# A change to a kernel

A Trainium2 kernel in Tile for eight cores. Each change is traced through the code before it is run; then its result is given, and at the end why.

## The inputs

From the reference program:

~~~python
kernel_name = 'mk_vit_tower_d1_tok_img768_r4_1944f4'
~~~

The reference program's inputs, by name, type and shape, before any split over the cores:

~~~text
x: bfloat16 [32, 3, 96, 96]
L0_tok_ln1_g: bfloat16 [768]
L0_tok_ln1_b: bfloat16 [768]
L0_tok_Wl: bfloat16 [768, 192]
L0_tok_bl: bfloat16 [192]
L0_tok_ln2_g: bfloat16 [192]
L0_tok_ln2_b: bfloat16 [192]
L0_attn_W_qkv: bfloat16 [192, 576]
L0_attn_b_qkv: bfloat16 [576]
L0_attn_W_out: bfloat16 [192, 192]
L0_attn_b_out: bfloat16 [192]
L0_ffn_w_router: bfloat16 [192, 8]
L0_ffn_wi: bfloat16 [8, 192, 768]
L0_ffn_wo: bfloat16 [8, 768, 192]
~~~

## The kernel

This version passes the check below.

~~~python
import ml_dtypes
import numpy as np
from concourse import mybir
from concourse.libnrt import PhysicalAddress, get_dma_mask_from_physical, logical_to_physical_core_id
BF = mybir.dt.bfloat16
F32 = mybir.dt.float32
ACT = mybir.ActivationFunctionType
ALU = mybir.AluOpType
AX = mybir.AxisListType
EPS = 1e-5
NEG = -30000.0
def input_shard_spec():
    return {"x": (("core_a", "core_b", "hbm"), None, None, None)}
class Consts:
    def __init__(self):
        self.cols, self.at, self.n = [], {}, 0
    def add(self, name, a):
        full = np.zeros((128, a.shape[1]), np.float32)
        full[: a.shape[0]] = a
        self.at[name] = (self.n, a.shape[0], a.shape[1])
        self.n += a.shape[1]
        self.cols.append(full)
    def array(self):
        return np.concatenate(self.cols, axis=1)
def make_consts():
    c = Consts()
    c.add("ident", np.eye(128))
    a = np.zeros((100, 36))
    pos = np.zeros((100, 72))
    for i in range(2):
        for q in range(36):
            a[64 * i + q, q + 1 :] = NEG
            pos[64 * i + q, 36 * i + q] = 1
    c.add("aneg", a)
    c.add("aneg3", np.concatenate([np.tile(a, (1, 3)), np.zeros((100, 20))], axis=1))
    c.add("pos", pos)
    sel = np.zeros((24, 8, 128))
    for g in range(8):
        for j in range(3):
            sel[3 * g + j, g, 36 * j : 36 * j + 36] = -1
    c.add("sel", sel.reshape(24, 1024))
    o = np.zeros((108, 2, 128))
    for p in range(108):
        j = p // 36
        for par in range(2):
            o[p, par, 48 * par + 16 * j : 48 * par + 16 * j + 16] = 1
    c.add("oblk", o.reshape(108, 256))
    c.add("tri", np.triu(np.ones((72, 72))))
    c.add("trs", np.triu(np.ones((72, 72)), 1))
    c.add("ones", np.ones((128, 96)))
    c.add("iota", np.tile(np.repeat(np.arange(1, 46) - 64, 8), (72, 1)))
    c.add("mark", np.concatenate([-64 * np.eye(72), np.zeros((72, 56))], axis=1))
    return c
def kernel(tc, ins, outs):
    nc = tc.nc
    out = outs[0]
    C = make_consts()
    cdram = nc.inline_tensor(C.array().astype(ml_dtypes.bfloat16), "cbf")
    km = np.zeros((128, 3), np.float32)
    for p in range(112):
        if p % 64 < 48:
            km[p, (p % 64) // 16] = 0.25
    fdram = nc.inline_tensor(np.concatenate([np.eye(128, dtype=np.float32), km], axis=1), "cf32")
    V, A, G, T, SP = nc.vector, nc.scalar, nc.gpsimd, nc.tensor, nc.sync
    with (
        tc.sbuf_pool(name="w", bufs=1) as wp,
        tc.psum_pool(name="ps", bufs=1) as pp,
    ):
        nbank = [0]
        def bank(i, shape, dt=F32):
            nbank[0] += 1
            return pp.tile(shape, dt, tag=f"b{i}", name=f"ps{nbank[0]}")
        def sb(shape, dt, name):
            return wp.tile(shape, dt, name=name)
        E = mybir.EngineType
        region = tc.manual_schedule(engines={E.PE, E.Activation, E.DVE, E.Pool})
        region.__enter__()
        xt = sb([112, 43, 96], BF, "xt")
        wg = sb([112, 8, 194], BF, "wg")
        fil = sb([128, 512], BF, "fil")
        selt = sb([16, 80], BF, "selt")
        V.memset(selt[:], 0.0)
        V.memset(fil[:].bitcast(F32), 0.0)
        V.memset(xt[32:64, 0:24].bitcast(F32), 0.0)
        V.memset(wg[32:64].bitcast(F32), 0.0)
        def warm(b, n, cols=512):
            f = bank(b, [128, 512])
            for _ in range(n):
                T.matmul(f[:, 0:cols], fil[:, 0:128], fil[:, 0:cols], start=True, stop=True)
        x = ins["x"]
        Wl = ins["L0_tok_Wl"]
        wl = sb([48, 16, 192], BF, "wl")
        gb = sb([16, 2, 48], BF, "gb")
        wl_src = Wl[:, :].rearrange("(p k c) e -> c p k e", c=3, k=16)
        xv = x[:, :, :, :].rearrange("b c (hp p1) w -> c p1 b hp w", p1=16)
        def ldx(eng, c, b):
            eng.dma_start(out=xt[16 * c : 16 * c + 16, 6 * b : 6 * b + 6, :], in_=xv[c, :, b])
        def ldw(eng, c):
            eng.dma_start(out=wl[16 * c : 16 * c + 16], in_=wl_src[c])
        A.preload_act_table_set("natural_log_exp_and_others")
        G.dma_start(out=gb[:, 0], in_=ins["L0_tok_ln1_g"][:].rearrange("(p k) -> p k", p=16))
        G.affine_select(
            out=selt[:],
            in_=selt[:],
            compare_op=ALU.not_equal,
            fill=1.0,
            base=32,
            pattern=[[-1, 80]],
            channel_multiplier=1,
        )
        G.dma_start(out=gb[:, 1], in_=ins["L0_tok_ln1_b"][:].rearrange("(p k) -> p k", p=16))
        for c in range(3):
            ldw(SP, c)
        ldx(G, 0, 0)
        ldx(G, 1, 0)
        for c, b in ((2, 0), (2, 1), (0, 1), (2, 2), (0, 2), (0, 3), (2, 3)):
            ldx(SP, c, b)
        for c, b in ((1, 1), (1, 2), (1, 3)):
            ldx(G, c, b)
        bl = sb([1, 192], BF, "bl")
        g2 = sb([72, 192], BF, "g2")
        b2 = sb([72, 192], BF, "b2")
        G.dma_start(out=bl[:], in_=ins["L0_tok_bl"][:].rearrange("(o d) -> o d", o=1))
        cb = sb([128, C.n], BF, "cb")
        wr = sb([96, 2, 8], BF, "wr")
        cf = sb([128, 131], F32, "cf")
        wq = sb([97, 2, 576], BF, "wq")
        wo_ = sb([97, 2, 192], BF, "wout")
        SP.dma_start(out=wr[:], in_=ins["L0_ffn_w_router"][:, :].rearrange("(k p) c -> p k c", k=2))
        SP.dma_start(out=wo_[0:96], in_=ins["L0_attn_W_out"][:, :].rearrange("(k p) c -> p k c", k=2))
        SP.dma_start(out=cb[:, 0:128], in_=cdram[:, 0:128])
        SP.dma_start(out=wq[0:96], in_=ins["L0_attn_W_qkv"][:, :].rearrange("(k p) c -> p k c", k=2))
        SP.dma_start(out=cb[:, 128:], in_=cdram[:, 128:])
        SP.dma_start(out=cf[:], in_=fdram[:, :])
        G.dma_start(out=g2[:], in_=ins["L0_tok_ln2_g"][:].partition_broadcast(72))
        G.dma_start(out=wo_[96:97, 1, :], in_=ins["L0_attn_b_out"][:].rearrange("(o d) -> o d", o=1))
        G.dma_start(out=b2[:], in_=ins["L0_tok_ln2_b"][:].partition_broadcast(72))
        G.dma_start(out=wq[96:97, 1, :], in_=ins["L0_attn_b_qkv"][:].rearrange("(o d) -> o d", o=1))
        wia = sb([128, 8, 768], BF, "wia")
        wib = sb([128, 8, 384], BF, "wib")
        wo = sb([128, 8, 2, 3, 192], BF, "wo")
        wi_src = ins["L0_ffn_wi"]
        for e in range(0, 8, 4):
            SP.dma_start(out=wia[:, e : e + 4], in_=wi_src[e : e + 4, 0:128, :].rearrange("e p f -> p e f"))
        for k in range(2):
            SP.dma_start(
                out=wib[64 * k : 64 * k + 64],
                in_=wi_src[:, 128:192, 384 * k : 384 * k + 384].rearrange("e p f -> p e f"),
            )
        for e0, e1 in ((0, 4), (4, 8)):
            SP.dma_start(
                out=wo[:, e0:e1].rearrange("p e k s d -> p (e k) (s d)"),
                in_=ins["L0_ffn_wo"][e0:e1, :, :].rearrange("e (k p s) d -> p (e k) (s d)", k=2, s=3),
            )
        def K(name):
            o, r, n = C.at[name]
            return cb[0:r, o : o + n]
        ident = K("ident")
        aneg, aneg3, pos = K("aneg"), K("aneg3"), K("pos")
        sel = K("sel").rearrange("p (g m) -> p g m", g=8)
        oblk = K("oblk").rearrange("p (a b) -> p a b", a=2)
        def wide(name):
            o = C.at[name][0]
            return cb[0:72, o : o + 128]
        tri, trs, mark, o72 = wide("tri"), wide("trs"), wide("mark"), wide("ones")
        iota = K("iota").rearrange("p (c e) -> p c e", e=8)
        identf = cf[:, 0:128]
        kmask = cf[0:128, 128:131]
        eps = sb([128, 1], F32, "eps")
        V.memset(eps[:], EPS)
        on = sb([112, 96], BF, "on")
        V.memset(on[:], 1.0)
        V.memset(wg[0:48, :, 192:193], 1.0)
        V.memset(wg[64:112, :, 192:193], 1.0)
        xnT = sb([97, 2, 144], BF, "xnT")
        aT = sb([97, 2, 256], BF, "aT")
        xz = sb([97, 2, 3, 4, 128], BF, "xz")
        vblk = [sb([108, 2, 2, 2, 128], BF, f"vblk{pr}") for pr in range(2)]
        kb = [sb([128, 4, 128], BF, f"kb{hh}") for hh in range(2)]
        wqk = sb([97, 2, 2, 2, 128], BF, "wqk")
        wkm = sb([97, 2, 512], BF, "wkm")
        eo = sb([128, 4, 192], BF, "eo")
        ht = sb([128, 8, 6, 64], BF, "ht")
        every = sb([72, 7, 2, 192], BF, "every")
        def sm(name, shape, dt=F32):
            return wp.tile(shape, dt, name=name)
        def rstd_of(name, var_ap, shape):
            ln, r = sm(name + "l", shape), sm(name + "r", shape)
            A.activation(ln[:], var_ap, ACT.Ln, bias=eps[0:72])
            A.activation(r[:], ln[:], ACT.Exp, scale=-0.5)
            return r
        A.copy(
            xz[:].rearrange("p c j i m -> p (c j i m)").bitcast(F32).rearrange("p (a b) -> p a b", b=256),
            fil[0:97].bitcast(F32).unsqueeze(1).to_broadcast([97, 6, 256]),
        )
        A.copy(
            xt[:, 24:43].rearrange("p (o r) k -> p o (r k)", o=1).bitcast(F32),
            fil[0:112, 0:32].bitcast(F32)[:, 0:1].unsqueeze(2).to_broadcast([112, 1, 912]),
        )
        V.memset(wqk[:].bitcast(F32), 0.0)
        V.memset(wkm[:].bitcast(F32), 0.0)
        warm(7, 5)
        gp = bank(0, [48, 16])
        gq = bank(4, [48, 16])
        gbk = gb[:].rearrange("p g (k c) -> p g k c", c=3)
        def spread(dst, which):
            for c in range(3):
                T.matmul(dst[:], selt[:, 32 - 16 * c : 80 - 16 * c], gbk[:, which, :, c], start=(c == 0), stop=(c == 2))
        gs = sb([48, 16], F32, "gs")
        b1s = sb([48, 16], BF, "b1s")
        spread(gp, 0)
        V.tensor_copy(gs[:], gp[:])
        warm(7, 2)
        spread(gq, 1)
        warm(7, 1)
        for k in range(8):
            if k == 2:
                V.tensor_copy(b1s[:], gq[:])
            for s in range(2):
                o = wg[64 * s : 64 * s + 48, k, 0:192]
                i, g = wl[:, 8 * s + k], gs[:, 8 * s + k : 8 * s + k + 1]
                who = "VAVVAVVVAVVAVVAV"[2 * k + s]
                if who == "V":
                    V.tensor_scalar(o, i, g, None, ALU.mult)
                else:
                    A.activation(o, i, ACT.Copy, scale=g)
        Bp, cp_ = bank(1, [72, 192]), bank(3, [72, 192])
        for k in range(16):
            T.matmul(Bp[:], b1s[:, k : k + 1].to_broadcast([48, 72]), wl[:, k], start=(k == 0), stop=False)
        for k in range(8):
            T.matmul(cp_[:], on[:, 0:72], wg[:, k, 0:192], start=(k == 0), stop=(k == 7))
        for r0, r1_ in ((0, 12), (12, 24)):
            V.tensor_copy(xt[64:112, r0:r1_, 0:88], xt[0:48, r0:r1_, 8:96])
        xw = xt[:].rearrange("p r (w k) -> p (r w) k", k=16)
        yb = [bank(i, [128, 193]) for i in (2, 6)]
        y = [b[0:72] for b in yb]
        e2b = bank(0, [128, 2])
        e2 = e2b[0:72]
        xq = [sb([112, 640], BF, f"xq{t}") for t in range(2)]
        for t in range(2):
            G.memset(xq[t][:, 576:640].bitcast(F32), 0.0)
        def sq_of(t):
            A.activation(
                xq[t][:, 0:576].rearrange("p (k w) -> p w k", k=8), xw[:, t:144:2, 0:8], ACT.Square
            )
        sq_of(0)
        woc = sb([97, 2, 192], BF, "woc")
        wnm = sb([97, 2], F32, "wnm")
        def y_of(t, ks):
            for k in ks:
                T.matmul(yb[t][:], xw[:, t:256:2, k], wg[:, k, 0:193], start=(k == 0), stop=(k == 7))
        def e2_of(t):
            for k in range(8):
                T.matmul(
                    e2b[:, t : t + 1], xq[t][:, 72 * k : 72 * k + 128], on[:, 0:1], start=(k == 0), stop=(k == 7)
                )
        def per_t(name, shape, dt=F32):
            return [sb(shape, dt, f"{name}{t}") for t in range(2)]
        nmu, msq, var = per_t("nmu", [72, 1]), per_t("msq", [72, 1]), per_t("var", [72, 1])
        z, yy, u, h, hc = (per_t(n, [72, 192]) for n in ("z", "yy", "u", "h", "hc"))
        lnt, r1, r2, r3w = per_t("lnt", [72, 3]), per_t("r1", [72, 1]), per_t("r2", [72, 1]), per_t("r3w", [72, 96], BF)
        st3, mv3 = per_t("st3", [72, 6]), per_t("mv3", [72, 2])
        def nmu_of(t):
            V.tensor_scalar(nmu[t][:], y[t][:, 192:193], -1.0 / 768, None, ALU.mult)
        def msq_of(t):
            V.scalar_tensor_tensor(msq[t][:], y[t][:, 192:193], -1.0 / 768, nmu[t][:], ALU.mult, ALU.mult)
        def mom(t):
            nmu_of(t)
            msq_of(t)
        def var_of(t):
            V.scalar_tensor_tensor(var[t][:], e2[:, t : t + 1], 1.0 / 768, msq[t][:], ALU.mult, ALU.subtract)
            A.activation(lnt[t][:, 0:1], var[t][:], ACT.Ln, bias=eps[0:72])
            A.activation(r1[t][:], lnt[t][:, 0:1], ACT.Exp, scale=-0.5)
        junk = sb([72, 192], F32, "junk")
        cs = sb([72, 192], F32, "cs")
        ys, nm, v2 = per_t("ys", [72, 1]), per_t("nm", [72, 1]), per_t("v2", [72, 1])
        def nm_of(t):
            V.tensor_scalar(nm[t][:], ys[t][:], -1.0 / 192, None, ALU.mult)
        def z_of(t):
            V.scalar_tensor_tensor(z[t][:], cs[:], nmu[t][:], y[t][:, 0:192], ALU.mult, ALU.add)
        def yy_of(t):
            V.scalar_tensor_tensor(yy[t][:], z[t][:], r1[t][:], Bp[:], ALU.mult, ALU.add, accum_out=ys[t][:])
        def ln2(t):
            A.activation(junk[:], yy[t][:], ACT.Square, bias=nm[t][:], accum_out=v2[t][:])
            A.activation(lnt[t][:, 1:2], v2[t][:], ACT.Ln, scale=1.0 / 192, bias=eps[0:72])
            A.activation(r2[t][:], lnt[t][:, 1:2], ACT.Exp, scale=-0.5)
        def u_of(t):
            V.scalar_tensor_tensor(u[t][:], yy[t][:], nm[t][:], g2[:], ALU.add, ALU.mult)
        def h_of(t):
            V.scalar_tensor_tensor(h[t][:], u[t][:], r2[t][:], b2[:], ALU.mult, ALU.add)
        def ln3(t):
            V.bn_stats(st3[t][:], h[t][:])
        def hc_of(t):
            V.tensor_scalar(hc[t][:], h[t][:], mv3[t][:, 0:1], None, ALU.subtract)
        def qk_weights(kc):
            r = 96 + kc
            src = wq[0:r, kc, 288:384].rearrange("p (a j c) -> p a j c", a=2, j=3)
            for a in range(2):
                dst = wkm[0:r, kc, 64 * a : 64 * a + 432].rearrange("p (j x) -> p j x", x=144)[:, :, 0:16]
                G.tensor_copy(dst, src[:, a])
            for qk in range(2):
                src = wq[0:r, kc, 192 * qk : 192 * qk + 192].rearrange("p (h a c) -> p h a c", h=2, a=2)
                dst = wqk[0:r, kc, qk].rearrange("p h (a c) -> p h a c", a=2)[:, :, :, 0:48]
                G.tensor_copy(dst, src)
        wrs = bank(5, [96, 8])
        woT = bank(4, [96, 2, 2, 98], BF)
        wrc = sb([96, 2, 8], F32, "wrc")
        wrp = sb([96, 2, 17], BF, "wrp")
        woTs = sb([96, 2, 2, 98], BF, "woTs")
        wrss = sb([96, 8], F32, "wrss")
        rawh = sb([8, 2, 72], F32, "rawh")
        rawp = sb([8, 2, 2, 128], BF, "rawp")
        wrf = sb([97, 2, 9], F32, "wrf")
        wrx = sb([97, 2, 17], F32, "wrx")
        wor = sb([97, 2, 2, 9], BF, "wor")
        G.memset(xnT[96:97, 1, :], 1.0)
        G.memset(wrp[:, :, 16:17], -1.0)
        y_of(0, range(8))
        e2_of(0)
        T.matmul(Bp[:], on[0:1, 0:72], bl[:], start=False, stop=True)
        y_of(1, range(8))
        A.copy(cs[:], cp_[:])
        qk_weights(0)
        qk_weights(1)
        sq_of(1)
        mom(0)
        var_of(0)
        z_of(0)
        e2_of(1)
        mom(1)
        yy_of(0)
        var_of(1)
        z_of(1)
        nm_of(0)
        ln2(0)
        u_of(0)
        yy_of(1)
        nm_of(1)
        for kc in range(2):
            T.matmul(wrs[:], on[0:96, 0:96], wr[:, kc], start=(kc == 0), stop=(kc == 1))
        for dh in range(2):
            for kc in range(2):
                r = 96 + kc
                T.transpose(woT[:, dh, kc, 0:r], wo_[0:r, kc, 96 * dh : 96 * dh + 96], ident[0:r, 0:r])
        ln2(1)
        A.copy(wrss[:], wrs[:])
        u_of(1)
        G.tensor_scalar(wrss[:], wrss[:], 1.0 / 192, None, ALU.mult)
        G.tensor_tensor(
            out=wrc[:], in0=wr[:], in1=wrss[:].unsqueeze(1).to_broadcast([96, 2, 8]), op=ALU.subtract
        )
        G.tensor_copy(wrp[:, :, 0:8], wrc[:])
        G.tensor_tensor(out=wrp[:, :, 8:16], in0=wrc[:], in1=wrp[:, :, 0:8], op=ALU.subtract)
        A.copy(woTs[:, :, 0, 0:96], woT[:, :, 0, 0:96])
        A.copy(woTs[:, :, 1, 0:97], woT[:, :, 1, 0:97])
        for hh in range(2):
            G.memset(kb[hh][:].bitcast(F32), 0.0)
        warm(7, 8)
        h_of(0)
        ln3(0)
        h_of(1)
        V.bn_aggr(mv3[0][:], st3[0][:])
        ln3(1)
        hc_of(0)
        V.bn_aggr(mv3[1][:], st3[1][:])
        hc_of(1)
        for t in range(2):
            A.activation(lnt[t][:, 2:3], mv3[t][:, 1:2], ACT.Ln, bias=eps[0:72])
            A.activation(r3w[t][:], lnt[t][:, 2:3].to_broadcast([72, 96]), ACT.Exp, scale=-0.5)
        S = [[bank(((1, 2), (7, 3))[hh][par], [100, 2, 3, 36]) for par in range(2)] for hh in range(1)]
        def s_mask(hh):
            for par in range(2):
                T.matmul(
                    S[hh][par][:].rearrange("p t j k -> p (t j) k"),
                    ident[0:100, 0:100],
                    aneg.unsqueeze(1).to_broadcast([100, 6, 36]),
                    start=True,
                    stop=True,
                )
        warm(7, 3)
        opb = [bank((5, 4)[t], [128, 488]) for t in range(2)]
        for t in range(2):
            T.matmul(opb[t][:], fil[:, 0:128], fil[:, 0:488], start=True, stop=True)
        s_mask(0)
        warm(7, 1)
        htp = [bank((0, 6)[t], [96, 2, 72]) for t in range(2)]
        r3p = bank(3, [96, 2, 72])
        hT = per_t("hT", [96, 2, 72])
        op = [o[0:72, 0:192] for o in opb]
        rhp = [o[0:8, 192:264] for o in opb]
        def op_h(t):
            T.matmul(op[t], ident[0:72, 0:72], hcp[t][:, 0], start=True, stop=False, skip_group_check=True)
            T.matmul(op[t], ident[0:72, 0:72], hcp[t][:, 1], start=False, stop=True, skip_group_check=True)
        def to_T(t):
            for kc in range(2):
                T.transpose(htp[t][:, kc], hc[t][:, 96 * kc : 96 * kc + 96], identf[0:72, 0:72])
        def to_r3(t):
            T.matmul(r3p[:, t], r3w[t][:], ident[0:72, 0:72], start=True, stop=True)
        def to_xnT(t):
            V.tensor_tensor(
                out=xnT[0:96, :, t::2],
                in0=hT[t][:],
                in1=r3p[:, t].unsqueeze(1).to_broadcast([96, 2, 72]),
                op=ALU.mult,
            )
        def raw_h(t):
            for kc in range(2):
                T.matmul(rhp[t], wrc[:, kc], hT[t][:, kc], start=(kc == 0), stop=(kc == 1))
        for t in range(2):
            to_T(t)
        for t in range(2):
            A.copy(hT[t][:], htp[t][:])
        for t in range(2):
            to_r3(t)
        hcp = per_t("hcp", [72, 2, 192], BF)
        for t in range(2):
            G.tensor_copy(hcp[t][:, 0], hc[t][:])
            G.tensor_tensor(out=hcp[t][:, 1], in0=hc[t][:], in1=hcp[t][:, 0], op=ALU.subtract)
        wrr = bank(7, [97, 2, 17])
        for kc in range(2):
            r = 96 + kc
            for dh in range(2):
                T.matmul(
                    wrr[0:r, kc], woTs[:, dh, kc, 0:r], wrp[:, dh], start=(dh == 0), stop=(dh == 1)
                )
        for t in range(2):
            to_xnT(t)
        A.copy(wrx[0:96, 0], wrr[0:96, 0])
        A.copy(wrx[0:97, 1], wrr[0:97, 1])
        raw_h(0)
        raw_h(1)
        for j in range(3):
            G.memset(xz[96:97, 1, j, :, 36 * j : 36 * j + 36], 1.0)
        for j in range(3):
            G.tensor_copy(
                xz[0:96, :, j, :, 36 * j : 36 * j + 36],
                xnT[0:96].rearrange("p c (i q) -> p c i q", i=4),
            )
        for kc in range(2):
            r = 96 + kc
            G.tensor_scalar(wnm[0:r, kc : kc + 1], wrx[0:r, kc, 16:17], 1.0 / 192, None, ALU.mult)
            G.tensor_tensor(out=wrf[0:r, kc, 0:8], in0=wrx[0:r, kc, 0:8], in1=wrx[0:r, kc, 8:16], op=ALU.add)
            G.tensor_scalar(wrf[0:r, kc, 8:9], wrx[0:r, kc, 16:17], -1.0 / 192, None, ALU.mult)
            G.tensor_copy(wor[0:r, kc, 0], wrf[0:r, kc])
            G.tensor_tensor(out=wor[0:r, kc, 1], in0=wrf[0:r, kc], in1=wor[0:r, kc, 0], op=ALU.subtract)
        qs = [sb([128, 144], BF, f"qs{hh}") for hh in range(2)]
        kp, kq = bank(7, [128, 144]), bank(6, [128, 3, 144])
        qp = [bank((3, 0)[hh], [128, 144]) for hh in range(2)]
        xnr = [xnT[0 : 96 + kc, kc] for kc in range(2)]
        def proj(dst, w):
            for kc in range(2):
                T.matmul(dst, w(kc, 96 + kc), xnr[kc], start=(kc == 0), stop=(kc == 1))
        proj(kp[:], lambda kc, r: wqk[0:r, kc, 1, 0])
        V.tensor_tensor(
            out=kb[0][:, :, 0:108].rearrange("p i (j k) -> p i j k", j=3),
            in0=kp[:].rearrange("p (i k) -> p i k", i=4).unsqueeze(2).to_broadcast([128, 4, 3, 36]),
            in1=kmask.unsqueeze(1).unsqueeze(3).to_broadcast([128, 4, 3, 36]),
            op=ALU.mult,
        )
        proj(qp[0][:], lambda kc, r: wqk[0:r, kc, 0, 0])
        A.copy(qs[0][:], qp[0][:])
        for j in range(3):
            proj(kq[:, j], lambda kc, r: wkm[0:r, kc, 128 * j : 128 * j + 128])
        A.activation(
            kb[1][:, :, 0:108].rearrange("p i (j k) -> p i j k", j=3),
            kq[:].rearrange("p j (i k) -> p i j k", i=4),
            ACT.Copy,
            scale=0.25,
        )
        for kc in range(2):
            r = 96 + kc
            A.activation(woc[0:r, kc], wo_[0:r, kc], ACT.Identity, bias=wnm[0:r, kc : kc + 1])
        proj(qp[1][:], lambda kc, r: wqk[0:r, kc, 0, 1])
        V.tensor_copy(qs[1][:], qp[1][:])
        mx = sb([100, 2, 2, 2, 3], BF, "mx")
        for t in range(2):
            A.copy(rawh[:, t], rhp[t])
        for pr in range(2):
            G.memset(vblk[pr][:].bitcast(F32), 0.0)
        for hh in range(2):
            G.memset(aT[:, hh, 144:256].bitcast(F32), 0.0)
        G.memset(aT[96:97, 1, 0:144], 1.0)
        G.memset(rawp[:].bitcast(F32), 0.0)
        G.tensor_copy(rawp[:, 0, :, 0:72], rawh[:])
        G.tensor_tensor(out=rawp[:, 1, :, 0:72], in0=rawh[:], in1=rawp[:, 0, :, 0:72], op=ALU.subtract)
        def s_of(hh):
            for im in range(4):
                for par in range(2):
                    t, i, b = im // 2, im % 2, 64 * par
                    T.matmul(
                        S[hh][par][64 * i : 64 * i + 36, t],
                        qs[hh][b : b + 48, 36 * im : 36 * im + 36],
                        kb[hh][b : b + 48, im, 0:108],
                        start=False,
                        stop=True,
                        skip_group_check=True,
                    )
            for par in range(2):
                V.tensor_reduce(mx[:, par, :, hh], S[hh][par][:], AX.X, ALU.max)
        s_of(0)
        S.append([bank((7, 3)[par], [100, 2, 3, 36]) for par in range(2)])
        s_mask(1)
        s_of(1)
        st_ = [bank((0, 6)[par], [128, 2, 4, 36]) for par in range(2)]
        for par in range(2):
            T.matmul(
                st_[par][:].rearrange("p h (t i) q -> p (h t) (i q)", t=2),
                aneg3,
                pos.unsqueeze(1).to_broadcast([100, 4, 72]),
                start=True,
                stop=True,
            )
        for hh in range(2):
            for im in range(4):
                for par in range(2):
                    b = 64 * par
                    T.matmul(
                        st_[par][:, hh, im],
                        kb[hh][b : b + 48, im],
                        qs[hh][b : b + 48, 36 * im : 36 * im + 36],
                        start=False,
                        stop=True,
                        skip_group_check=True,
                    )
        vps = [bank((1, 2)[pr], [128, 2, 4, 3, 16]) for pr in range(2)]
        def v_of(im):
            for j in range(3):
                for kc in range(2):
                    r = 96 + kc
                    T.matmul(
                        vps[im // 2][:, im % 2, :, j],
                        xz[0:r, kc, j, im],
                        wq[0:r, kc, 384:576].rearrange("p (g j d) -> p g j d", g=4, j=3)[:, :, j],
                        start=(kc == 0),
                        stop=(kc == 1),
                    )
        def v_out(pr, engs):
            for par, eng in enumerate(engs):
                base = vblk[pr][:].rearrange("p i h a c -> p (i h) (a c)")
                eng(
                    base[:, :, 176 * par : 176 * par + 48],
                    vps[pr][0:108].rearrange("p i (h a) j d -> p (i h) a (j d)", h=2)[:, :, par],
                )
        v_of(0)
        mxT = sb([24, 128], BF, "mxT")
        tp = bank(7, [24, 100], BF)
        T.transpose(tp[:], mx[:].rearrange("p a t h j -> p (a t h j)"), ident[0:100, 0:100])
        V.tensor_copy(mxT[:, 0:100], tp[:])
        v_of(1)
        v_out(0, (V.tensor_copy, V.tensor_copy))
        op_h(0)
        pT = [sb([128, 2, 4, 36], BF, f"pT{par}") for par in range(2)]
        mxi = mxT[:].rearrange("p (i q) -> p i q", i=2)[:, :, 0:36]
        for par in range(2):
            for hh in range(2):
                for t in range(2):
                    T.matmul(
                        st_[par][:, hh, 2 * t : 2 * t + 2],
                        sel[:, 4 * par + 2 * t + hh],
                        mxi,
                        start=False,
                        stop=True,
                        skip_group_check=True,
                    )
        v_of(2)
        v_of(3)
        for hh in range(2):
            for par in range(2):
                A.activation(pT[par][:, hh], st_[par][:, hh], ACT.Exp)
        v_out(1, (V.tensor_copy, V.tensor_copy))
        dn = [bank((3, 7)[hh], [128, 144]) for hh in range(2)]
        av = [bank((1, 2)[hh], [128, 144]) for hh in range(2)]
        ld, rd = per_t("ld", [96, 144]), per_t("rd", [96, 144])
        for hh in range(2):
            for par in range(2):
                T.matmul(
                    dn[hh][:],
                    oblk[:, par],
                    pT[par][0:108, hh].rearrange("p i q -> p (i q)"),
                    start=(par == 0),
                    stop=(par == 1),
                )
            A.activation(ld[hh][:], dn[hh][0:96], ACT.Ln)
        warm(6, 1)
        for hh in range(2):
            A.activation(rd[hh][:], ld[hh][:], ACT.Exp, scale=-1.0)
        for hh in range(2):
            for im in range(4):
                for par in range(2):
                    T.matmul(
                        av[hh][:, 36 * im : 36 * im + 36],
                        vblk[im // 2][:, im % 2, hh, par],
                        pT[par][0:108, hh, im],
                        start=(par == 0),
                        stop=(par == 1),
                    )
        for hh in range(2):
            V.tensor_tensor(out=aT[0:96, hh, 0:144], in0=av[hh][0:96], in1=rd[hh][:], op=ALU.mult)
        op_h(1)
        rawb = bank(0, [128, 2, 9])
        raw = rawb[0:72]
        for pt in range(2):
            for t in range(2):
                T.matmul(
                    rawb[:, t, 0:8],
                    rawp[:, pt, t],
                    ident[0:8, 0:8],
                    start=(t == 0 and pt == 0),
                    stop=True,
                    skip_group_check=True,
                )
        def logit(hh):
            r = 96 + hh
            for t in range(2):
                for pt in range(2):
                    T.matmul(
                        rawb[:, t],
                        aT[0:r, hh, t::2],
                        wor[0:r, hh, pt],
                        start=False,
                        stop=True,
                        skip_group_check=True,
                    )
        def oproj(hh):
            r = 96 + hh
            for t in range(2):
                T.matmul(
                    opb[t][:, 0:192], aT[0:r, hh, t::2], woc[0:r, hh], start=False, stop=True, skip_group_check=True
                )
        for hh in range(2):
            logit(hh)
        for hh in range(2):
            oproj(hh)
        warm(7, 1)
        xn2 = per_t("xn2", [72, 192], BF)
        top = sb([72, 2, 8], F32, "top")
        M = sb([72, 2, 2, 8], BF, "M")
        var4 = sm("var4", [72, 2])
        for t in range(2):
            V.max(top[:, t], raw[:, t, 0:8])
        V.tensor_tensor(
            out=M[:],
            in0=raw[:, :, 0:8].unsqueeze(2).to_broadcast([72, 2, 2, 8]),
            in1=top[:, :, 0:2].unsqueeze(3).to_broadcast([72, 2, 2, 8]),
            op=ALU.is_equal,
        )
        ex, dl = sb([72, 2, 8], F32, "ex"), sb([72, 2, 8], F32, "dl")
        den, rden, gr = sm("den", [72, 2]), sm("rden", [72, 2]), sm("gr", [72, 2])
        mean = per_t("mean", [72, 1])
        V.tensor_tensor(
            out=dl[:], in0=raw[:, :, 0:8], in1=top[:, :, 0:1].to_broadcast([72, 2, 8]), op=ALU.subtract
        )
        for t in range(2):
            V.tensor_tensor(out=mean[t][:], in0=raw[:, t, 8:9], in1=mv3[t][:, 0:1], op=ALU.add)
        for t in range(2):
            A.copy(xn2[t][:], op[t])
        sqj = per_t("sqj", [72, 192])
        for t in range(2):
            A.activation(sqj[t][:], op[t], ACT.Square, scale=192.0**-0.5, accum_out=var4[:, t : t + 1])
        r4 = rstd_of("r4", var4[:], [72, 2])
        pbb = bank(3, [128, 2, 2, 8])
        pb = pbb[0:72]
        T.matmul(
            pbb[:].rearrange("p t k e -> p t (k e)"),
            tri,
            M[:, 0].rearrange("p k e -> p (k e)").unsqueeze(1).to_broadcast([72, 2, 16]),
            start=True,
            stop=True,
        )
        T.matmul(pbb[:, 0], trs, M[:, 1], start=False, stop=True, skip_group_check=True)
        T.matmul(pbb[:, 1], tri, M[:, 1], start=False, stop=True, skip_group_check=True)
        for t in range(2):
            T.matmul(
                pbb[:, :, 1],
                o72,
                M[:, t, 0].unsqueeze(1).to_broadcast([72, 2, 8]),
                start=False,
                stop=True,
                skip_group_check=True,
            )
        T.matmul(pbb[:], mark, M[:].rearrange("p t k e -> p (t k e)"), start=False, stop=True, skip_group_check=True)
        warm(7, 3)
        D = per_t("D", [72, 45, 8], BF)
        De = per_t("De", [72, 8, 64], BF)
        for t in range(2):
            G.memset(De[t][:].bitcast(F32), 0.0)
        G.memset(ht[:].bitcast(F32), 0.0)
        G.memset(every[:].bitcast(F32), 0.0)
        pf = sb([72, 2, 8], BF, "pf")
        V.tensor_reduce(pf[:], pb.rearrange("p t k e -> p t e k"), AX.X, ALU.min)
        def slots(t):
            V.tensor_tensor(
                out=D[t][:],
                in0=iota,
                in1=pf[:, t].unsqueeze(1).to_broadcast([72, 45, 8]),
                op=ALU.is_equal,
            )
        slots(0)
        slots(1)
        for t in range(2):
            G.tensor_copy(De[t][:, :, 0:45], D[t][:].rearrange("p c e -> p e c"))
        V.tensor_tensor(out=dl[:], in0=dl[:], in1=r4[:].unsqueeze(2).to_broadcast([72, 2, 8]), op=ALU.mult)
        ein = [sb([128, 8, 45], BF, f"ein{kc}") for kc in range(2)]
        eps_ = [bank((2, 6)[kc], [128, 45, 8]) for kc in range(2)]
        for t in range(2):
            T.matmul(eps_[0][:], xn2[t][:, 0:128], D[t][:], start=(t == 0), stop=(t == 1))
        for t in range(2):
            T.matmul(eps_[1][:], xn2[t][:, 64:192], D[t][:], start=(t == 0), stop=(t == 1))
        def ein_out(eng, e0, e1):
            eng(ein[0][:, e0:e1], eps_[0][:].rearrange("p c e -> p e c")[:, e0:e1])
        ein_out(A.copy, 0, 1)
        ein_out(A.copy, 1, 3)
        ein_out(A.copy, 3, 8)
        A.activation(ex[:], dl[:], ACT.Exp)
        def ein1_out(k, eng):
            eng(ein[1][64 * k : 64 * k + 64], eps_[1][64:128].rearrange("p c e -> p e c"))
        ein1_out(0, V.tensor_copy)
        ein1_out(1, A.copy)
        V.tensor_reduce(den[:], ex[:], AX.X, ALU.add)
        V.reciprocal(rden[:], den[:])
        G.tensor_tensor(out=gr[:], in0=rden[:], in1=r4[:], op=ALU.mult)
        gate = sb([72, 2, 8], BF, "gate")
        G.tensor_tensor(out=gate[:], in0=ex[:], in1=gr[:].unsqueeze(2).to_broadcast([72, 2, 8]), op=ALU.mult)
        groups = ((0, 2, 1, 3), (2, 5, 7, 2), (5, 8, 0, 6))
        hp = []
        for e0, e1, b0, b1 in groups:
            hp.append([bank(b, [128, e1 - e0, 3, 45]) for b in (b0, b1)])
        def first(g, k, ea, eb):
            e0 = groups[g][0]
            for e, s in ((e, s) for e in range(ea, eb) for s in range(3)):
                T.matmul(
                    hp[g][k][:, e - e0, s],
                    wia[:, e, 384 * k + s : 384 * k + 384 : 3],
                    ein[0][:, e],
                    start=(e == e0 and s == 0),
                    stop=False,
                    skip_group_check=True,
                )
        for e in range(2):
            for k in range(2):
                first(0, k, e, e + 1)
        for g, k in ((1, 0), (1, 1), (2, 0)):
            first(g, k, *groups[g][0:2])
        cT = sb([128, 2, 4, 72], BF, "cT")
        gs_ = sb([128, 4], F32, "gs_")
        cpT = [opb[t][:, 192:480].rearrange("p (r n) -> p r n", r=4) for t in range(2)]
        gp_ = opb[0][:, 480:488].rearrange("p (r j) -> p r j", j=2)
        for t in range(2):
            for pr in range(4):
                dp = De[t][:, 2 * pr : 2 * pr + 2].rearrange("p e c -> p (e c)")
                T.matmul(cpT[t][:, pr], dp, ident[0:72, 0:72], start=False, stop=True, skip_group_check=True)
        first(2, 1, *groups[2][0:2])
        for t in range(2):
            for pr in range(4):
                dp = De[t][:, 2 * pr : 2 * pr + 2].rearrange("p e c -> p (e c)")
                T.matmul(
                    gp_[:, pr], dp, gate[:, t, 2 * pr : 2 * pr + 2], start=False, stop=True, skip_group_check=True
                )
        for j in range(2):
            V.tensor_copy(gs_[64 * j : 64 * j + 64, :], gp_[64 * j : 64 * j + 64, :, j])
        for (e0, e1, _, _), hg in zip(groups, hp):
            for e in range(e0, e1):
                for s in range(3):
                    for k in range(2):
                        r = slice(64 * k, 64 * k + 64)
                        T.matmul(
                            hg[k][:, e - e0, s],
                            wib[r, e, s::3],
                            ein[1][r, e],
                            start=False,
                            stop=True,
                            skip_group_check=True,
                        )
            A.activation(ht[:, e0:e1, 0:3, 0:45], hg[0][:], ACT.Relu)
            V.tensor_scalar(ht[:, e0:e1, 3:6, 0:45], hg[1][:], 0.0, None, ALU.max)
        for t in range(2):
            A.copy(cT[:, t], cpT[t])
        zps = [bank((1, 3, 7, 2)[pr], [128, 192]) for pr in range(4)]
        for pr in range(4):
            for f in range(6):
                k, s = f // 3, f % 3
                for j in range(2):
                    T.matmul(
                        zps[pr][64 * j : 64 * j + 64],
                        ht[:, 2 * pr + j, f],
                        wo[:, 2 * pr + j, k, s],
                        start=(f == 0),
                        stop=(f == 5),
                        skip_group_check=True,
                    )
            if pr % 2:
                A.activation(eo[:, pr], zps[pr][:], ACT.Copy, scale=gs_[:, pr : pr + 1])
            else:
                V.tensor_scalar(eo[:, pr], zps[pr][:], gs_[:, pr : pr + 1], None, ALU.mult)
        res = sb([72, 2, 192], BF, "res")
        for pr in range(4):
            for t in range(2):
                T.matmul(op[t], cT[:, t, pr], eo[:, pr], start=False, stop=True, skip_group_check=True)
        V.tensor_scalar(res[:, 0], op[0], mean[0][:], None, ALU.add)
        A.activation(res[:, 1], op[1], ACT.Identity, bias=mean[1][:])
        region.__exit__(None, None, None)
        with tc.collective(replica_groups=[list(range(8))], shared_outs=[every[:]], sems=1) as cc:
            for arm in tc.SwitchCoreId([mybir.EngineType.Pool], n=128):
                rank = arm.logical % 8
                total = 0
                if rank == 0:
                    cc.wait_entry_barrier(synchronizes=[every[:]])
                    for r in range(1, 8):
                        src = logical_to_physical_core_id(arm.logical - rank + r)
                        total += bin(get_dma_mask_from_physical(src, arm.pa.phys)).count("1")
                    cc.wait_inc(cc.sems[0], total, acquire=[every[:]])
                else:
                    dst = PhysicalAddress.from_phys(logical_to_physical_core_id(arm.logical - rank))
                    cc.remote_dma(
                        every[:, rank - 1],
                        res[:],
                        remote_sem=cc.sems[0],
                        pid=dst.pnc,
                        routing_id=dst.rid,
                        dma_engine_mask=get_dma_mask_from_physical(arm.pa.phys, dst.phys),
                    )
        ov = out[:, :, :].rearrange("(r i) n d -> r (i n d)", r=8).rearrange("r (p f) -> p r f", p=72)
        SP.dma_start(out=ov[:, 0], in_=res[:].rearrange("p t d -> p (t d)"))
        SP.dma_start(out=ov[:, 1:8], in_=every[:].rearrange("p r t d -> p r (t d)"))
~~~

## The check

Each version is built for the chip and then run in the instruction-level simulator with its race detector on. The run must end, and the outputs must be finite and agree with the reference within bounds. A version can fail by a data race, a semaphore race, a deadlock, NaN or inf, wrong values, a read of memory that it has not written, or a refusal by the build. The simulator fills memory that was never written with NaN and refuses most reads of bytes that still belong to an earlier tile. Tile gives a tile its slot at its first write; tiles of one tag take their slots in the order in which the code first writes them, while other ready work may be reordered; a deadlock over slots is found when the kernel is built. The race detector takes semaphore waits and drains, with what follows from them, as order. Queue order serves between TensorE's matmuls and transposes, except in the row-tile case below; on another engine it does not order a compute instruction's write after an earlier compute instruction's read, whatever the distance. It also counts as data races, when nothing orders them, two engines on one PSUM bank and 32-partition quadrant, reads included; two matmuls from different row tiles of one tiling mode into one bank and quadrant; and two Pool instructions in which different Q7 cores both read or both write the same 16 partitions, the cores being counted from each operand's start partition. A wait on an engine's compute instruction covers its earlier compute instructions. Most reads of SBUF or PSUM bytes last written under another tensor's name are refused, padding included.

## Change 1, to the kernel above

~~~diff
--- before.py
+++ after.py
@@ -227,8 +227,10 @@
         Bp, cp_ = bank(1, [72, 192]), bank(3, [72, 192])
         for k in range(16):
             T.matmul(Bp[:], b1s[:, k : k + 1].to_broadcast([48, 72]), wl[:, k], start=(k == 0), stop=False)
-        for k in range(8):
-            T.matmul(cp_[:], on[:, 0:72], wg[:, k, 0:192], start=(k == 0), stop=(k == 7))
+        def colsum(ks):
+            for k in ks:
+                T.matmul(cp_[:], on[:, 0:72], wg[:, k, 0:192], start=(k == 0), stop=(k == 7))
+        colsum(range(6))
         for r0, r1_ in ((0, 12), (12, 24)):
             V.tensor_copy(xt[64:112, r0:r1_, 0:88], xt[0:48, r0:r1_, 8:96])
         xw = xt[:].rearrange("p r (w k) -> p (r w) k", k=16)
@@ -316,17 +318,28 @@
         G.memset(xnT[96:97, 1, :], 1.0)
         G.memset(wrp[:, :, 16:17], -1.0)
         y_of(0, range(8))
+        colsum(range(6, 8))
         e2_of(0)
+        y_of(1, range(8))
         T.matmul(Bp[:], on[0:1, 0:72], bl[:], start=False, stop=True)
-        y_of(1, range(8))
+        sq_of(1)
+        e2_of(1)
         A.copy(cs[:], cp_[:])
         qk_weights(0)
+        for hh in range(2):
+            G.memset(kb[hh][:].bitcast(F32), 0.0)
+        for pr in range(2):
+            G.memset(vblk[pr][:].bitcast(F32), 0.0)
+        for j in range(3):
+            G.memset(xz[96:97, 1, j, :, 36 * j : 36 * j + 36], 1.0)
+        for hh in range(2):
+            G.memset(aT[:, hh, 144:256].bitcast(F32), 0.0)
+        G.memset(aT[96:97, 1, 0:144], 1.0)
+        G.memset(rawp[:].bitcast(F32), 0.0)
         qk_weights(1)
-        sq_of(1)
         mom(0)
         var_of(0)
         z_of(0)
-        e2_of(1)
         mom(1)
         yy_of(0)
         var_of(1)
@@ -353,8 +366,6 @@
         G.tensor_tensor(out=wrp[:, :, 8:16], in0=wrc[:], in1=wrp[:, :, 0:8], op=ALU.subtract)
         A.copy(woTs[:, :, 0, 0:96], woT[:, :, 0, 0:96])
         A.copy(woTs[:, :, 1, 0:97], woT[:, :, 1, 0:97])
-        for hh in range(2):
-            G.memset(kb[hh][:].bitcast(F32), 0.0)
         warm(7, 8)
         h_of(0)
         ln3(0)
@@ -382,7 +393,6 @@
         for t in range(2):
             T.matmul(opb[t][:], fil[:, 0:128], fil[:, 0:488], start=True, stop=True)
         s_mask(0)
-        warm(7, 1)
         htp = [bank((0, 6)[t], [96, 2, 72]) for t in range(2)]
         r3p = bank(3, [96, 2, 72])
         hT = per_t("hT", [96, 2, 72])
@@ -429,8 +439,6 @@
         A.copy(wrx[0:97, 1], wrr[0:97, 1])
         raw_h(0)
         raw_h(1)
-        for j in range(3):
-            G.memset(xz[96:97, 1, j, :, 36 * j : 36 * j + 36], 1.0)
         for j in range(3):
             G.tensor_copy(
                 xz[0:96, :, j, :, 36 * j : 36 * j + 36],
@@ -467,20 +475,14 @@
             ACT.Copy,
             scale=0.25,
         )
+        proj(qp[1][:], lambda kc, r: wqk[0:r, kc, 0, 1])
+        V.tensor_copy(qs[1][:], qp[1][:])
+        mx = sb([100, 2, 2, 2, 3], BF, "mx")
+        for t in range(2):
+            A.copy(rawh[:, t], rhp[t])
         for kc in range(2):
             r = 96 + kc
             A.activation(woc[0:r, kc], wo_[0:r, kc], ACT.Identity, bias=wnm[0:r, kc : kc + 1])
-        proj(qp[1][:], lambda kc, r: wqk[0:r, kc, 0, 1])
-        V.tensor_copy(qs[1][:], qp[1][:])
-        mx = sb([100, 2, 2, 2, 3], BF, "mx")
-        for t in range(2):
-            A.copy(rawh[:, t], rhp[t])
-        for pr in range(2):
-            G.memset(vblk[pr][:].bitcast(F32), 0.0)
-        for hh in range(2):
-            G.memset(aT[:, hh, 144:256].bitcast(F32), 0.0)
-        G.memset(aT[96:97, 1, 0:144], 1.0)
-        G.memset(rawp[:].bitcast(F32), 0.0)
         G.tensor_copy(rawp[:, 0, :, 0:72], rawh[:])
         G.tensor_tensor(out=rawp[:, 1, :, 0:72], in0=rawh[:], in1=rawp[:, 0, :, 0:72], op=ALU.subtract)
         def s_of(hh):
@@ -581,7 +583,7 @@
                     stop=(par == 1),
                 )
             A.activation(ld[hh][:], dn[hh][0:96], ACT.Ln)
-        warm(6, 1)
+        warm(6, 2)
         for hh in range(2):
             A.activation(rd[hh][:], ld[hh][:], ACT.Exp, scale=-1.0)
         for hh in range(2):
~~~

### Trace

1. Hunks in order.
- `cp_` (tag b3, [72,192]) is now summed by `colsum(range(6))`, with `colsum(range(6, 8))` after `y_of(0, ...)`.
- `y_of(1)` precedes the closing `Bp` matmul. `sq_of(1)` and `e2_of(1)` move ahead of `A.copy(cs[:], cp_[:])`.
- Pool memsets of `kb`, `vblk`, `xz` row 96, `aT` and `rawp` move between `qk_weights(0)` and `qk_weights(1)`; their old sites go.
- One `warm(7, 1)` is dropped, and `warm(6, 1)` becomes `warm(6, 2)`.
- The `woc` activations go below `proj(qp[1])`, `qs[1]`, `mx` and `rawh`.

2. Does the split sum keep its accumulation? Trips k=0..5 run first, with start only at k=0; k=6 and 7 follow, with stop at k=7. `start=(k == 0)` is therefore issued once. Between the halves TensorE writes `yb` (banks 2, then 6 later). The Trainium skill says that a first-matmul flag clears only the bank holding its own output, so bank 3 keeps its bits. k=6 and 7 add, and the result is the same eight terms.

3. Can tag b3 deadlock on its slot? After `cp_`, the next b3 tile in code order is `r3p = bank(3, ...)`, first written in `to_r3`. `colsum(range(6, 8))` and `A.copy(cs[:], cp_[:])` both come before it, so no `cp_` access follows its successor's first write.

4. `Bp` (b1): its sixteen products open at k=0, and `on[0:1, 0:72], bl[:]` closes the group with start=False. Moving `y_of(1)` ahead touches bank 6 only. `Bp` is first read in `yy_of(0)`, further down. Its value is unchanged.

5. Does the early `e2_of(1)` destroy column 0 before `var_of(0)` reads it? Both columns lie in bank 0. `e2_of(0)` finishes k=0..7 in `e2b[:, 0:1]`. `e2_of(1)` at k=0 clears the bits of the bank but writes only `e2b[:, 1:2]`; cleared bits leave the data in place. No matmul adds to column 0 afterwards, so `var_of(0)` reads the finished sum. The bank is also busy with TensorE alone until then, and the DVE read follows it through a Tile dependency.

6. Could PE and Activation wait on each other? PE order: y0, the last two column sums, e2(0), y1, Bp close, e2(1). Activation order: sq(0), sq(1), `cs`. e2(1) waits for sq(1), which needs only `xt` and its `xq[1]` tile; `cs` waits for the column sums, issued before e2(1). No edge points back. `xq[1][:, 576:640]` is still zeroed by Pool in the earlier loop, so the 128-wide slice at k=7 (504..631) is written.

7. Are the early memsets still before their data?
- `kb[0]` data come from the DVE multiply after `proj(kp...)`, and `kb[1]` from a later activation.
- `vblk` data come from `v_out`.
- `aT[0:96, hh, 0:144]` comes after `rd`; bytes 144:256 are disjoint from it.
- `rawp` copies follow `rawh`.
- `xz` row 96 follows the early `A.copy` that zeroes `xz`, a cross-engine write-after-write that Tile tracks; later Pool copies touch `xz[0:96]`.

Each tile has its own name in `wp`, so no slot is shared and the space total does not change.

8. Do neighbouring Pool writes use different Q7 cores on one location? By start partition, `xz[96:97]` and `aT[96:97]` use core 0, while `vblk` and `aT[:, hh, 144:256]` reach partition 96 with core 6. The same 16 partitions, then. The bytes differ: `vblk`, `xz` and `aT` are separate tiles, and `aT` columns 144:256 and 0:144 do not meet. `qk_weights(1)` writes `wkm` and `wqk`, separate again. The detector looks at partitions without bytes, so with no Pool wait this would matter, but then `xnT[96:97]` (core 0) followed by `wkm[0:97]` (core 6) would already have been counted in the version that passes. A small doubt stays.

9. Overlapping Pool writes are only `rawp` memset then `rawp` copy: eight partitions from 0, core 0 both times.

10. Warm-ups: dropping `warm(7, 1)` leaves bank 7 to go from `warm(7, 3)` to `wrr`. `warm(6, 2)` writes its tile after the Exp reads of `st_[1]`; its next owner is `eps_[1]`. Nothing reads either filler.

11. `woc` after `rawh`: `wnm` is written by Pool earlier, and `woc` is first read in `oproj`. `rawh` reads `rhp` before `op_h` restarts banks 5 and 4. `mx` is defined before `s_of`.

12. Forecast: no fault found. The riskiest new access is `e2_of(1)` ahead of the column 0 read, closed by its output `e2b[:, t : t + 1]` and retained data. The remaining doubt is the Pool core rule in step 8.

Verdict before the run: it passes the check (chance of passing: 88 in 100).

### Result

The version passed the check.

## Why change 1 passed

A near version read memory that it had not written, or went out of bounds:

~~~text
concourse.bass_interp.WorkerFailure: Worker process crashed during simulation: 1 (exit code 1), 2 (exit code 1), 3 (exit code 1), 4 (exit code 1), 5 (exit code 1), 6 (exit code 1), 7 (exit code 1), 8 (exit code 1)
Worker 1 raised RuntimeError: Attempt to read data for sbuf tensor xq1_252 (id: 40) accessed memory that's uninitialized
(The other workers' errors are in this exception's `raised`, and on stderr.)
~~~

From that version to this one:

~~~diff
--- before.py
+++ after.py
@@ -323,6 +323,6 @@
         y_of(1, range(8))
         T.matmul(Bp[:], on[0:1, 0:72], bl[:], start=False, stop=True)
+        sq_of(1)
         e2_of(1)
-        sq_of(1)
         A.copy(cs[:], cp_[:])
         qk_weights(0)
~~~

`e2_of(1)` was most easily broken by its new early position. It reads `xq[1][:, 72 * k : 72 * k + 128]` for k=0..7, columns 0 to 631. `G.memset(xq[t][:, 576:640].bitcast(F32), 0.0)` fills only the tail; columns 0 to 575 come only from the Square in `sq_of(1)`. The line that keeps the read right is `sq_of(1)`, printed directly before `e2_of(1)`. Tile orders a read after writes that precede it in the code, so PE waits for Activation.

The near version differs only in swapping these two lines. There the read came first in the code, with no earlier write of columns 0 to 575 to wait for. Its message names `xq1_252` as uninitialized in SBUF, which fits the k=0 read of columns 0 to 127. The kernel before the change also printed `sq_of(1)` ahead of `e2_of(1)`.

The other risk closes too. The k=0 start of `e2_of(1)` clears bank 0's bits and not its data, by the PSUM page, so column 0 of `e2b` survives for `var_of(0)`. The split sum keeps one start, at k=0, and writes to other banks do not touch bank 3's bits.

On a chip. No chip run of this version is shown, and a pass in the simulator leaves that open.

The trace in hindsight. Step 6 decided it: "e2(1) waits for sq(1)", with the slice 504..631 at k=7, which recounts correctly; step 5 closed column 0.

Step 9 is false as worded: "Overlapping Pool writes are only `rawp` memset then `rawp` copy". `De[t]` is also zeroed by `G.memset` and then written by `G.tensor_copy` over columns 0:45. Both start at partition 0, so the cores agree, and the change does not touch them.

Two smaller slips change nothing. Step 7 calls 144:256 of `aT` bytes, but these are bf16 columns. Step 2 names bank 6 beside bank 2, but only `y_of(0)`, in bank 2, stands between the two halves of the sum; `y_of(1)` comes after both.

Step 8 argues from what "no Pool wait" before `wkm[0:97]` would bring; the waits Tile emits are not printed, so that one stands there is inferred from the pass. The pass settles its doubt for the checker: the moved memsets raised no report.

To carry over. When a change moves a reader of a tile earlier, check that every write of the columns it reads, squares and padding alike, still stands before it in the code, because Tile makes a read wait only for writes that precede it.
